# A change to a kernel

A Trainium2 kernel in raw Bass. Each change is traced through the code before it is run; then its result is given, and at the end why.

## The inputs

From the reference program:

~~~python
kernel_name = 'mk_sandwich_d1_jaxref_r8_d59c61'
~~~

The reference program's inputs, by name, type and shape:

~~~text
L0_attn_inputs: float32 [2, 1024, 128]
L0_attn_ln1_g: float32 [128]
L0_attn_ln1_b: float32 [128]
L0_attn_Wq: float32 [128, 16, 8]
L0_attn_Wk: float32 [128, 16, 8]
L0_attn_Wv: float32 [128, 16, 8]
L0_attn_Whq: float32 [16, 8, 32]
L0_attn_Whk: float32 [16, 8, 32]
L0_attn_Wo: float32 [16, 8, 128]
L0_attn_ln2_g: float32 [128]
L0_attn_ln2_b: float32 [128]
L0_attn_W1: float32 [128, 512]
L0_attn_b1: float32 [512]
L0_attn_W2: float32 [512, 128]
L0_attn_b2: float32 [128]
L0_ffn_ln1_w: float32 [4, 128]
L0_ffn_ln2_w: float32 [4, 128]
L0_ffn_wq: float32 [4, 128, 1024]
L0_ffn_wk: float32 [4, 128, 256]
L0_ffn_wv: float32 [4, 128, 256]
L0_ffn_wo: float32 [4, 1024, 128]
L0_ffn_wr: float32 [4, 128, 8]
L0_ffn_wg: float32 [4, 8, 128, 256]
L0_ffn_wu: float32 [4, 8, 128, 256]
L0_ffn_wd: float32 [4, 8, 256, 128]
~~~

## The kernel

This version passes the check below. Parts that the changes do not touch are left out, as marked.

~~~python
from contextlib import ExitStack
import numpy as np
import concourse.bass as bass
from concourse import mybir
F32 = mybir.dt.float32
F32R = mybir.dt.float32r
BF16 = mybir.dt.bfloat16
ALU = mybir.AluOpType
ACT = mybir.ActivationFunctionType
AX = mybir.AxisListType
P = 128
B, SEQ, D = 2, 1024, 128
TPB = SEQ // P
NT = B * TPB
H1, F1, NB, MLP = 16, 8, 32, 512
HG = 4
NG1 = H1 // HG
MCH = MLP // P
CLUSTER = 0.1
L, NH, NKV, HD, FF, E = 4, 16, 4, 64, 256, 8
GQ = NH // NKV
WE = 2 * FF + 2 * D
TRI = [t * (t + 1) // 2 for t in range(TPB + 1)]
NEG = -1.0e9
CH = 512
NCH = SEQ // CH
TPC = TPB // NCH
HEADS = NKV * B
WG = GQ * HD + 2 * HD
def max_pieces(t):
    keys = (t + 1) * P
    return [(h, k0, min(k0 + CH, keys)) for h in range(GQ) for k0 in range(0, keys, CH)]
PIECES = [sum(len(max_pieces(i)) for i in range(t)) for t in range(TPB + 1)]
N_MAX2 = PIECES[TPB]
N_MAXED = N_MAX2 + 1
N_RING = 4
def ring_order():
    order = [("P", 0, c, u) for c in range(NCH) for u in range(3)]
    for n in range(HEADS):
        for c in range(NCH):
            order += [("M", n, t, m) for t in range(c * TPC, (c + 1) * TPC) for m in range(len(max_pieces(t)))]
            order += [("J", n, c)]
            if n + 1 < HEADS:
                order += [("P", n + 1, c, u) for u in range(3)]
    return order
RING = ring_order()
SLOT = {item: i for i, item in enumerate(RING)}
assert len(RING) % N_RING == 0
STEPS = [(t, kt) for t in range(TPB) for kt in range(t + 1)]
# ... lines 50 to 52 left out
    for key, (_, after) in plan.items():
# ... lines 54 to 56 left out
    def seen(a, engine):
        if a[0] == engine or "land" in (a[0], engine):
            return end[a]
        return end[a] + handover + late * (a[0] == "tensor")
    def arrive(key):
        ready[key] = max([0] + [seen(a, key[0]) for a in plan[key][1]])
    def start(key):
        if key[0] == "land":
            return ready[key]
        before = order["tensor"][-1][0] if order["tensor"] else "S"
        turn = key[0] == "tensor" and narrow and (key[1][0] in narrow) != (before in narrow)
        return max(ready[key], free.get(key[0], 0) + switch * bool(turn))
# ... lines 69 to 84 left out
    def stage(engine, name, cost, *after):
        plan[engine, name] = (cost, [a for a in after if a])
# ... lines 87 to 116 left out
CLUSTER_PREPARE = cluster_order(False, True)
CLUSTER_BOTH = cluster_order(True, True)
CLUSTER_ATTEND = cluster_order(True, False)
def attention_order():
    plan = {}
    def stage(engine, name, cost, *after):
        plan[engine, name] = (cost, [a for a in after if a])
    def step(g):
        return (g // TRI[TPB], *STEPS[g % TRI[TPB]])
    for g in range(HEADS * TRI[TPB]):
        n, t, kt = step(g)
        T = n * TPB + t
        def back(engine, what, k):
            return (engine, (what, *step(g - k))) if g >= k else None
        def tile(engine, what, k):
            return (engine, (what, *divmod(T - k, TPB))) if T >= k else None
# ... lines 133 to 136 left out
        stage("gpsimd", ("S", n, t, kt), 1390 * (kt > 0), ("scalar", ("S", n, t, kt)), back("gpsimd", "S", 1),
              tile("tensor", "D", 2) if kt == 1 else None)
        stage("tensor", ("V", n, t, kt), 460, ("scalar", ("S", n, t, kt)), back("tensor", "V", 1),
              tile("vector", "O", 2) if kt == 0 else None, ("tensor", ("D", n, 0)) if t == 0 else None)
        if kt == t:
            stage("tensor", ("D", n, t), 500, ("scalar", ("S", n, 0, 0)) if t == 0 else ("gpsimd", ("S", n, t, t)),
# ... lines 143 to 146 left out
    for j in range(NT // 2):
        stage("tensor", ("W", j), 1300, ("scalar", ("W", j - 4)) if j >= 4 else None, ("tensor", ("W", j - 1)) if j else None,
              ("tensor", ("P", 0, j // 4, 2)))
        stage("scalar", ("W", j), 600, ("tensor", ("W", j)))
    last = {}
    def then(engine, name, cost, *after):
        kind = engine, name[0]
        stage(engine, name, cost, last.get(kind), *after)
        last[kind] = engine, name
    for i, item in enumerate(RING):
        what, n, *part = item
        free = RING[i - N_RING] if i >= N_RING else None
        turn = [("tensor", RING[i - 1]) if i else None, free and ("scalar" if free[0] == "J" else "vector", free)]
        if what == "P":
            c, u = part
            older = (n, c - 1) if c else (n - 1, NCH - 1) if n else None
            stage("tensor", item, 675, *turn)
            then("vector", item, 1400, ("tensor", item), older and (("gpsimd", ("L", *older, u)) if u < 2 else ("vector", ("K", *older))))
            then("gpsimd", ("A", n, c, u), 1320, ("land", ("R", n, c)))
            attended = ("tensor", ("S", n - B, *((TPC - 1, TPC - 1) if u < 2 and c == 0 else (TPB - 1, TPB - 1)))) if n >= B else None
            then("scalar", ("H", n, c, u), 640 * (1 + (u == 2)), ("gpsimd", ("A", n, c, u)), older and ("land", ("Q", *older)), attended)
            if u < 2:
                then("gpsimd", ("L", n, c, u), 1320, ("scalar", ("H", n, c, u)), older and ("land", ("Q", *older)))
                continue
            then("vector", ("K", n, c), 700, ("scalar", ("H", n, c, u)))
            stage("sync", ("R", n, c), 2500, ("vector", item), older and ("gpsimd", ("A", *older, 2)))
            stage("land", ("R", n, c), 3400, ("sync", ("R", n, c)))
            stage("sync", ("Q", n, c, 0), 3400, ("scalar", ("H", n, c, 1)))
            stage("sync", ("Q", n, c, 1), 2300, ("gpsimd", ("L", n, c, 1)), ("sync", ("Q", n, c, 0)))
            stage("land", ("Q", n, c), 4000, ("sync", ("Q", n, c, 1)))
        elif what == "M":
            t, m = part
            _, k0, k1 = max_pieces(t)[m]
            stage("tensor", item, max(200, (k1 - k0) / 2.3) + 100 * (k1 == (t + 1) * P), ("land", ("Q", n, t // TPC)),
                  ("vector", ("K", n, t // TPC)), *turn)
            then("vector", item, 80 + 1.04 * (k1 - k0), ("tensor", item), ("tensor", ("J", n - 1, t // TPC)) if n else None)
        else:
            c = part[0]
            if c:
                then("vector", ("X", n), 150, last["vector", "M"])
            stage("tensor", item, 200, ("vector", ("X", n)) if c else last["vector", "M"], *turn)
            then("scalar", item, 280, ("tensor", item), ("land", ("J", n - 1, c)) if n else None)
            stage("sync", item, 560, ("scalar", item), ("sync", ("J", *((n, 0) if c else (n - 1, 1)))) if n or c else None)
            stage("land", item, 1800, ("sync", item))
    return planned(plan, "WKHRQJAXLDOVSPM", 150, 150, "VD", 110)
LAYER = attention_order()
def ds(i, n=1):
    return bass.ds(i, n)
class Norm:
    def __init__(self, sem, name, kind, eps, src, out, turned=None):
        self.square = None
        self.kind, self.eps, self.src, self.out, self.turned = kind, eps, src, out, turned
        self.vec, self.act, self.ten = sem(name + "_vec"), sem(name + "_act"), sem(name + "_ten")
        self.centred = 6 if kind == "ln" else 0
        self.var_ready = self.centred + 5
        self.out_ready = self.centred + 10
        self.steps_vec = self.out_ready + (0 if turned is None else (8 if turned == "split" else 4))
        self.steps_act = 5 + (4 if turned == "split" else 0)
        self.steps_ten = 4 if turned else 0
    def full(self, c):
        return self.out_ready + ([1, 2, 4, 6][c] if self.turned == "split" else c + 1)
def program(nc, x_in, ln1_g, ln1_b, Wq, Wk, Wv, Whq, Whk, Wo, ln2_g, ln2_b, W1, b1, W2, b2,
            f_ln1, f_ln2, wq, wk, wv, wo, wr, wg, wu, wd, cos_in, sin_in, out):
    with ExitStack() as ctx:
        def sem(name):
            return ctx.enter_context(nc.semaphore(name))
        def sb(name, shape, dt=F32, where=ctx):
            return where.enter_context(nc.sbuf_tensor(name, shape, dt))
        psA = ctx.enter_context(nc.psum_tensor("psA", [P, 6, 512], F32))
        psS, psM = psA[:, 0:4, :], psA[:, 4:6, :]
        psO = [ctx.enter_context(nc.psum_tensor(f"psO{i}", [P, 512], F32)) for i in range(2)]
        psG, psC, acc = psA[:, 0:3, :], psA[:, 3, :], [psO[0][:, :], psO[1][:, :], psA[:, 4, :], psA[:, 5, :]]
        psS1, psM1 = psA[:, 0:3, :], psA[:, 3:6, :]
        ring = [psA[:, i, :] for i in range(2, 6)]
        spare = [psA[:, 0, :], psA[:, 1, :], psO[0][:, :], psO[1][:, :]]
        outer = sb("outer", [P, NT, D])
# ... lines 223 to 231 left out
        identb = sb("identb", [P, P], BF16)
# ... lines 233 to 272 left out
        bd = sb("bd", [P, 2, H1 * NB], where=around)
        smm = sb("smm", [P, 2, H1], where=around)
        sms = sb("sms", [P, 2, H1], where=around)
        smr = sb("smr", [P, 2, H1], where=around)
        around.close()
        qst.append(sb("qst_1", [P, HG, SEQ], F32R, where=first))
        kst.append(sb("kst_1", [P, HG, SEQ], F32R, where=first))
        w_up = bd[:, 0, :]
        w_dn = bd[:, 1, :].rearrange("p (c d) -> p c d", c=MCH)
        v32 = outer[:, :, :].rearrange("p (i t) (h f) -> p i t h f", i=2, h=HG)
        first.close()
        second = ExitStack()
        xh = sb("xh", [P, NT * P], F32R, where=second)
        xl = sb("xl", [P, NT * P], F32R, where=second)
        wah = sb("wah", [P, NKV, WG], F32R, where=second)
        wal = sb("wal", [P, NKV, WG], F32R, where=second)
        wvh = sb("wvh", [P, NKV * HD], F32R, where=second)
        wvl = sb("wvl", [P, NKV * HD], F32R, where=second)
        wos = sb("wos", [P, NKV, 2, D], where=second)
        cosT = sb("cosT", [P, SEQ], where=second)
        sinT = sb("sinT", [P, SEQ], where=second)
        maskq = sb("maskq", [P, P], BF16, where=second)
        maskk = sb("maskk", [P, P], BF16, where=second)
        ones64 = sb("ones64", [P, HD], where=second)
        qs2 = [sb(f"qs2_{b}", [P, NCH, GQ, CH], F32R, where=second) for b in range(B)]
        ks = [sb(f"ks_{b}", [P, 2, SEQ], F32R, where=second) for b in range(B)]
        vv = [outer[:, :, :].rearrange("p t d -> p (t d)").rearrange("p (t n) -> p t n", t=TPB),
              sb("vv_1", [P, TPB, NKV * HD], where=second)]
        mxp = sb("mxp", [P, 2, GQ * TPC], where=second)
        mxq = sb("mxq", [P, NCH, GQ * TPC], where=second)
        mrow2 = [sb(f"mrow2_{c}", [GQ * TPC, P], F32R, where=second) for c in range(NCH)]
        prob_only = ExitStack()
        prob = sb("prob", [P, 4, 512], where=prob_only)
        prob_only.close()
        weights_only = ExitStack()
        wst = sb("wst", [P, NKV, WG], where=weights_only)
        wvst = sb("wvst", [P, NKV * HD], where=weights_only)
        weights_only.close()
        prob_only = sb("prob_held", [P, 4, 512], where=second)
        psum_k = xw
        rden = sb("rden", [P, 256], where=second)
        att = sb("att", [P, 2, 256], where=second)
        wrs = sb("wrs", [P, E], where=second)
# ... lines 316 to 324 left out
        attn_only = ExitStack()
        ra = sb("ra", [P, 3, CH], where=attn_only)
        rb = sb("rb", [P, 3, CH], where=attn_only)
        rbp = sb("rbp", [P, 3, CH], where=attn_only)
        qs1 = [sb(f"qs1_{b}", [P, NCH, GQ, CH], F32R, where=attn_only) for b in range(B)]
        attn_only.close()
        halves = normed[:, :, :].rearrange("p t d -> p (t d)").bitcast(F32R).rearrange("p (a u n) -> p a u n", a=2, u=2)
# ... lines 332 to 350 left out
        kept = nc.dram_tensor("outer_kept", (P, NT * D), F32, kind="Internal").ap()
# ... lines 352 to 357 left out
        s_lg, s_sma, s_sme, s_smb = sem("logits_in_psum"), sem("cluster_max_off"), sem("cluster_exp"), sem("cluster_sum_inverted")
        s_smn = sem("cluster_normed")
        s_v32c, s_v32 = sem("v32_constants"), sem("v32_filled")
        s_tmc, s_tmh, s_tml = sem("stack1_constants"), sem("stack1_high"), sem("stack1_low")
        s_tt1, s_st, s_stv = sem("stacks1_turned"), sem("q_stack1_stored"), sem("k_stack1_stored")
        s_mm1, s_mr1, s_mt1, s_mc1 = sem("max1_scores"), sem("max1_taken"), sem("max1_turned"), sem("max1_copied")
        s_row, s_w2 = sem("max1_in_stack"), sem("mlp_weights_loaded")
        s_qk1, s_ex1, s_pv1 = sem("scores1"), sem("exp1"), sem("pv1")
        s_oc1, s_ot1, s_on1 = sem("out1_copied"), sem("out1_turned"), sem("out1_normed")
        s_a1t, s_a1s, s_wo1, s_wo1x = sem("attn1_turned"), sem("attn1_stored"), sem("wo1_in_psum"), sem("wo1_added")
        s_up1, s_re1, s_dn1, s_dx1 = sem("up1_in_psum"), sem("relu1"), sem("down1_in_psum"), sem("down1_added")
        s_r1, s_r2 = sem("outer1_updated"), sem("outer2_updated")
        s_cs2, s_cs1, s_c2l = sem("constants2_made"), sem("constants1_zeroed"), sem("constants2_loaded")
        s_aw, s_ew = sem("attention_weights_loaded"), sem("expert_weights_loaded")
        s_wsh, s_wsl = sem("attention_weights_high"), sem("attention_weights_low")
        s_ksp, s_tb, s_tbs = sem("outer_kept"), sem("tables_turned"), sem("tables_stored")
        s_vp, s_vs = sem("values_in_psum"), sem("values_stored")
        s_pj, s_rp, s_rot = sem("qk2_in_psum"), sem("rope_products"), sem("rope_halves_swapped")
        s_ad, s_hi, s_lo, s_kl, s_dup = sem("roped"), sem("stack2_high"), sem("q_stack2_low"), sem("k_stack2_low"), sem("stacks2_stored")
        s_ms, s_mr, s_jt, s_mc, s_rw = (sem("max2_scores"), sem("max2_taken"), sem("max2_turned"), sem("max2_copied"),
                                        sem("max2_in_stack"))
        s_qk, s_ex, s_su, s_pv = sem("scores2"), sem("exp2"), sem("probabilities_summed"), sem("pv2")
        s_dn, s_rd, s_at, s_wo, s_wx = (sem("denominator_in_psum"), sem("denominator_inverted"),
                                        sem("attention_normed"), sem("wo2_in_psum"), sem("wo2_added"))
        s_cl1, s_cl2 = sem("clipped_after_attention"), sem("clipped_after_experts")
        s_rl, s_rv, s_re = sem("router_logits_in_psum"), sem("router_steps"), sem("router_exp")
        s_eh, s_el = sem("expert_weights_high"), sem("expert_weights_low")
        s_gu, s_si, s_hf, s_hh, s_hl = (sem("gate_up_in_psum"), sem("silu"), sem("hidden_full"),
                                        sem("hidden_high"), sem("hidden_low"))
        s_cb, s_hc, s_se = sem("routing_weights_in_psum"), sem("hidden_weighted"), sem("expert_selected")
        s_cz = sem("routing_rows_zeroed")
        s_ct, s_cth, s_ctl = sem("routing_weights_turned"), sem("routing_weights_high"), sem("routing_weights_low")
        s_yd, s_yc, s_yt, s_yx = sem("down2_in_psum"), sem("experts_copied"), sem("experts_turned"), sem("experts_added")
        N_ROUTE = 19
        N_UNIT = 8
        AHEAD = 3
        PV_FREE = 2 * TPB + 2
        N_CS2 = 10 + E + 5
        def norm_vector(v, n, run=0, gain=None, bias=None, start=()):
            for s, value in start:
                v.wait_ge(s, value)
            base, k = run * n.steps_vec, 0
            abase, tbase = run * n.steps_act, run * n.steps_ten
            def done(ins):
                nonlocal k
                k += 1
                ins.then_inc(n.vec, 1)
            def own():
                v.wait_ge(n.vec, base + k)
            x = n.src
            if n.kind == "ln":
                done(nc.vector.tensor_reduce(tot[:, :], n.src[:, :, :], AX.X, ALU.add))
                own()
                done(nc.vector.tensor_scalar(mean[:, :], tot[:, :], 1.0 / D, None, ALU.mult))
                own()
                for c in range(4):
# ... lines 414 to 417 left out
            for c in range(4):
                v.wait_ge(n.act, abase + c + 1)
                done(nc.vector.tensor_reduce(vsum[:, 4 * c:4 * c + 4], n.square[:, 4 * c:4 * c + 4, :], AX.X, ALU.add))
            own()
            done(nc.vector.tensor_scalar(veps[:, :], vsum[:, :], 1.0 / D, n.eps, ALU.mult, ALU.add))
# ... lines 423 to 425 left out
            for c in range(4):
                ts = slice(4 * c, 4 * c + 4)
                done(nc.vector.tensor_tensor(n.out[:, ts, :], x[:, ts, :], rstd[:, ts].unsqueeze(2).broadcast_to([P, 4, D]), ALU.mult))
            def whole(c, dst):
                v.wait_ge(n.ten, tbase + c + 1)
                if bias is None:
                    done(nc.vector.tensor_scalar(dst, psM[:, c % 2, :], gain, None, ALU.mult))
                else:
                    done(nc.vector.tensor_scalar(dst, psM[:, c % 2, :], gain, bias, ALU.mult, ALU.add))
            def low(c):
                v.wait_ge(n.act, abase + 6 + c)
                done(nc.vector.tensor_tensor(xl[:, c * 512:(c + 1) * 512], xw[:, c % 2, :],
                                             xh[:, c * 512:(c + 1) * 512], ALU.subtract))
# ... lines 439 to 466 left out
        def norm_tensor(t, n, run=0):
            vbase = run * n.steps_vec
            for c in range(4):
                t.wait_ge(n.vec, vbase + n.out_ready - 3 + c)
                if c >= 2:
                    t.wait_ge(n.vec, vbase + n.full(c - 2))
                for i in range(4):
                    ins = nc.tensor.transpose(psM[:, c % 2, i * P:(i + 1) * P], normed[:, 4 * c + i, :], ident[:, :])
                ins.then_inc(n.ten, 1)
        block = ctx.enter_context(nc.Block())
        @block.sync
        def _(sp):
# ... lines 479 to 509 left out
            def expert_weights(l, e):
                sp.wait_ge(s_el, l * E + e + 1)
                sp.dma_start(est[:, 0:FF], wg[ds(l), ds(e), :, :].rearrange("a e d n -> (a e d) n")).then_inc(s_ew, 16)
                sp.dma_start(est[:, FF:2 * FF], wu[ds(l), ds(e), :, :].rearrange("a e d n -> (a e d) n")).then_inc(s_ew, 16)
                for f in range(2):
                    sp.dma_start(est[:, 2 * FF + f * D:2 * FF + (f + 1) * D],
                                 wd[ds(l), ds(e), f * P:(f + 1) * P, :].rearrange("a e p d -> (a e p) d")).then_inc(s_ew, 16)
            with sp.Fori(0, L) as l:
                sp.wait_ge(s_cl1, l + 1)
                sp.dma_start(wst[:, :, 0:GQ * HD], wq[ds(l), :, :].rearrange("a d (g n) -> (a d) g n", g=NKV)).then_inc(s_aw, 16)
                for j in range(2):
                    k0 = (GQ + j) * HD
                    sp.dma_start(wst[:, :, k0:k0 + HD], wk[ds(l), :, :].rearrange("a d (g n) -> (a d) g n", g=NKV)).then_inc(s_aw, 16)
                sp.dma_start(wvst[:, :], wv[ds(l), :, :].rearrange("a d n -> (a d) n")).then_inc(s_aw, 16)
                for g in range(NKV):
# ... lines 525 to 560 left out
        N_GAIN = 16 * (4 + 3)
        N_W1 = 16 * (2 * L + 2 + MCH + 2 * H1)
        N_AW = 16 * (5 + 4 * NKV)
        @block.gpsimd
        def _(g_):
            g = nc.gpsimd
            g_.sem_inc(s_su, 4)
            g_.sem_inc(s_hl, 4)
            g.memset(bd[:, :, :], 0.0).then_inc(s_const, 1)
            g.memset(ident[:, :], 0.0).then_inc(s_cs1, 1)
            g_.wait_ge(s_cs1, 1)
            g.affine_select(out=ident[:, :], in_=ident[:, :], compare_op=ALU.not_equal, fill=1.0, base=0,
                            pattern=[[-1, P]], channel_multiplier=1).then_inc(s_const, 1)
            g_.wait_ge(s_const, 2)
            g.tensor_scalar(identr[:, :], ident[:, :], 1.0, 1.0, ALU.mult, ALU.mult).then_inc(s_const, 1)
            g.memset(tmq[:, :, :, 96:104].bitcast(F32), 0.0).then_inc(s_tmc, 1)
            g.memset(tmk[:, :, :, 96:104].bitcast(F32), 1.0).then_inc(s_tmc, 1)
            g_.wait_ge(n0.vec, n0.centred)
            g.memset(outer[:, :, :], 0.0).then_inc(s_v32c, 1)
            g_.wait_ge(s_v32c, 1)
            g.memset(v32[:, :, :, :, F1:F1 + 1], 1.0).then_inc(s_v32c, 1)
            for u in range(2 * NT):
                dst = (qb, kb)[u // NT][:, u % NT, :].rearrange("p (h n) -> p h n", h=H1)
                g_.wait_ge(s_smb, 2 * u + 2)
                g.tensor_tensor(dst, dst, smr[:, u % 2, :].unsqueeze(2).broadcast_to([P, H1, NB]), ALU.mult).then_inc(s_smn, 1)
            g_.wait_ge(s_v32c, 2)
            g_.wait_ge(s_qkv_sb, NT)
            with g_.Fori(0, NG1) as gg:
                for b in range(B):
                    it = gg * B + b
                    g_.wait_ge(s_pv1, it * 2 * TPB + 2)
                    g.tensor_copy(v32[:, b, :, :, 0:F1],
                                  qkv[:, b * TPB:(b + 1) * TPB, ds(gg * (HG * F1) + 2 * P, HG * F1)]
                                  .rearrange("p t (h f) -> p t h f", h=HG)).then_inc(s_v32, 1)
            g_.wait_ge(s_r1, 1)
            g.memset(maskq[:, :], 0.0).then_inc(s_cs2, 1)
            g.memset(maskk[:, :], 0.0).then_inc(s_cs2, 1)
            g.memset(ones64[:, :], 1.0).then_inc(s_cs2, 1)
            g.memset(identb[:, :], 0.0).then_inc(s_cs2, 1)
            for b in range(B):
                g.memset(qs2[b][0:HD, :, :, :].bitcast(F32), 0.0).then_inc(s_cs2, 1)
                g.memset(ks[b][0:HD, 1, :].bitcast(F32), 0.0).then_inc(s_cs2, 1)
            g.memset(zeros[:, :].bitcast(F32), 0.0).then_inc(s_cs2, 1)
            g.tensor_tensor(selcol[:, :], ident[:, 0:E], ident[:, 32:32 + E], ALU.add).then_inc(s_cs2, 1)
            for e in range(E):
                g.memset(order[:, e:e + 1], float(E - e)).then_inc(s_cs2, 1)
            g_.wait_ge(s_cs2, 10 + E)
            g.affine_select(out=identb[:, :], in_=identb[:, :], compare_op=ALU.not_equal, fill=1.0, base=0,
                            pattern=[[-1, P]], channel_multiplier=1).then_inc(s_cs2, 1)
            g.affine_select(out=maskq[:, :], in_=maskq[:, :], compare_op=ALU.is_ge, fill=NEG, base=0,
                            pattern=[[-1, P]], channel_multiplier=1).then_inc(s_cs2, 1)
            g.affine_select(out=maskk[:, :], in_=maskk[:, :], compare_op=ALU.is_ge, fill=NEG, base=0,
                            pattern=[[1, P]], channel_multiplier=-1).then_inc(s_cs2, 1)
            for b in range(B):
                g.memset(ks[b][0:1, 1, :].bitcast(F32), 1.0).then_inc(s_cs2, 1)
            def ready(le, e, ee):
                g_.wait_ge(s_eh, le + 1)
                g.tensor_tensor(el[ee][:, :], est[:, :], eh[ee][:, :], ALU.subtract).then_inc(s_el, 1)
                g.tensor_copy(sel[:, ee, :], selcol[:, ds(e)].broadcast_to([P, P])).then_inc(s_se, 1)
            with g_.Fori(0, L) as l:
                ready(l * E, 0, 0)
                for what, n, *i in LAYER["gpsimd"]:
                    if what == "S":
                        t, kt = i
                        if kt < 1:
                            continue
                        it = l * HEADS + n
                        i = TRI[t] + kt
                        g_.wait_ge(s_ex, it * TRI[TPB] + i + 5)
                        if kt == 1:
                            g_.wait_ge(s_dn, it * TPB + t + 1)
# ... lines 632 to 635 left out
                        g.tensor_tensor(psum_k[:, t % 2, :], before, prob[:, i % 4, :],
                                        ALU.add).then_inc(s_su, 1 if kt > 1 else 2 + (t == 1))
                        continue
                    c, w = i
                    u = (l * HEADS + n) * NCH + c
                    if what == "A":
                        g_.wait_ge(s_rot, 64 * (u + 1))
                        g.tensor_tensor(ra[:, w, :], ra[:, w, :], rbp[:, w, :], ALU.add).then_inc(s_ad, 1)
                    elif what == "L":
                        g_.wait_ge(s_hi, 4 * u + w + 1)
# ... lines 646 to 649 left out
                nothing = zeros[:, :].unsqueeze(1).broadcast_to([P, NT, P])
                g.tensor_tensor(combT[:, :].rearrange("p (a n) -> p a n", a=NT), nothing, nothing, ALU.add).then_inc(s_cz, 1)
                def experts(ep, last):
                    for ee in range(2):
                        e = ep * 2 + ee
                        for i in range(N_UNIT):
                            n = (l * E + e) * N_UNIT + i
                            g_.wait_ge(s_hh, n + 5)
                            g.tensor_tensor(hidl[:, i % 4, :], hid[:, i % 4, :], hidh[:, i % 4, :], ALU.subtract).then_inc(s_hl, 1)
                            if i == 4 and not (last and ee == 1):
                                ready(l * E + e + 1, e + 1, 1 - ee)
# ... lines 661 to 664 left out
        def _(a):
# ... lines 666 to 678 left out
            for u in range(2 * NT):
                dst = (qb, kb)[u // NT][:, u % NT, :]
                a.wait_ge(s_sma, 2 * u + 2)
                act(dst, dst, ACT.Exp).then_inc(s_sme, 1)
            a.wait_ge(s_tmc, 2)
            a.wait_ge(s_smn, 2 * NT)
# ... lines 685 to 737 left out
            def split_high(le, ee):
                a.wait_ge(s_ew, 64 * le + 64)
                a.wait_ge(s_yd, N_UNIT * le + 4)
                act(eh[ee][:, :], est[:, :], ACT.Copy).then_inc(s_eh, 1)
            with a.Fori(0, L) as l:
# ... lines 743 to 748 left out
                for what, n, *i in LAYER["scalar"]:
# ... lines 750 to 764 left out
                    elif what == "J":
                        u, c = it * NCH + i[0], i[0]
                        a.wait_ge(s_jt, u + 1)
                        if n:
                            a.wait_ge(s_rw, 16 * (u - 1))
                        act(mrow2[c][:, :], ring[SLOT["J", n, c] % N_RING][0:GQ * TPC, 0:P], ACT.Copy, scale=-1.0).then_inc(s_mc, 1)
                    elif what == "H":
                        c, w = i
                        u, cs = it * NCH + c, slice(c * CH, (c + 1) * CH)
                        if n >= B and w:
                            a.wait_ge(s_qk, (it - B) * TRI[TPB] + (TRI[TPC] if w == 1 and c == 0 else TRI[TPB]))
                        a.wait_ge(s_ad, 3 * u + w + 1)
                        if w < 2:
# ... lines 778 to 780 left out
                        else:
                            act(ks[b][0:HD, 0, cs], ra[0:HD, 2, :], ACT.Copy).then_inc(s_hi, 1)
                            act(ks[b][HD:P, 1, cs], ra[HD:P, 2, :], ACT.Copy).then_inc(s_hi, 1)
                norm_scalar(a, n6, l, start=((s_cl1, l + 2),))
                a.wait_ge(s_rv, N_ROUTE * l + 3)
                act(rt[0][:, :, :], rt[0][:, :, :], ACT.Exp).then_inc(s_re, 1)
                def silu(n, i):
                    a.wait_ge(s_gu, n + 1)
                    a.wait_ge(s_hf, n + 1)
                    act(gate[:, i % 2, :], psG[:, 2 * i % 3, :], ACT.Silu).then_inc(s_si, 1)
                def experts(ep, last):
                    n0 = (l * (E // 2) + ep) * 2 * N_UNIT
                    for i in range(2 * N_UNIT):
                        if not (last and i == 2 * N_UNIT - 1):
                            silu(n0 + i + 1, (i + 1) % (2 * N_UNIT))
                        a.wait_ge(s_hc, n0 + i + 2)
                        a.wait_ge(s_yd, n0 + i + 9)
                        act(hidh[:, i % 4, :], hid[:, i % 4, :], ACT.Copy).then_inc(s_hh, 1)
                        if i % N_UNIT == 3 and not (last and i > N_UNIT):
                            le = (l * (E // 2) + ep) * 2 + i // N_UNIT
                            split_high(le + 1, 1 - i // N_UNIT)
# ... lines 802 to 814 left out
        def _(t_):
# ... lines 816 to 845 left out
            def heads(order, g, b, g_next, b_next):
                it, it_next = g * B + b, g_next * B + b_next
                for what, *i in order["tensor"]:
# ... lines 849 to 878 left out
                    elif what == "S":
                        n = i[0]
                        c, kt, h = n // (TPB * HG), n // HG % TPB, n % HG
                        if n == 0:
                            t_.wait_ge(s_row, 16 * it + 16)
                        t_.wait_ge(s_ex1, it * N_S1 + max(n + 1, 3))
                        mm(psS1[:, n % 3, :], kst[b][:, h, kt * P:(kt + 1) * P], qst[b][:, h, c * 512:(c + 1) * 512],
                           start=True, stop=True).then_inc(s_qk1, 1)
# ... lines 887 to 918 left out
            for c in range(4):
                t_.wait_ge(s_a1s, c + 1)
                for i in range(4):
                    T = 4 * c + i
# ... lines 923 to 925 left out
            def up1(c):
                t_.wait_ge(n2.vec, n2.full(c))
                for m in range(MCH):
                    n = c * MCH + m
                    if n >= 4:
                        t_.wait_ge(s_re1, n - 3)
                    mm(psS[:, n % 4, :], w_up[:, m * P:(m + 1) * P], xT[:, c * 512:(c + 1) * 512],
                       start=True, stop=True).then_inc(s_up1, 1)
# ... lines 934 to 948 left out
            for i in range(2):
# ... lines 950 to 952 left out
                ins.then_inc(s_tb, 1)
            t_.wait_ge(s_cs2, N_CS2)
            with t_.Fori(0, L) as l:
                norm_tensor(t_, n5, l)
                def vacant(item):
                    if SLOT[item] < N_RING:
                        return
                    what, n, *part = RING[SLOT[item] - N_RING]
                    it = l * HEADS + n
                    if what == "P":
                        t_.wait_ge(s_rp, 2 * (3 * (it * NCH + part[0]) + part[1] + 1))
                    elif what == "M":
                        t_.wait_ge(s_mr, it * N_MAXED + PIECES[part[0]] + part[1] + 1)
                    else:
                        t_.wait_ge(s_mc, it * NCH + part[0] + 1)
                def bank_of(item):
                    return ring[SLOT[item] % N_RING]
                def project(n, c, w):
                    g, b = n // B, n % B
                    xs = slice(b * SEQ + c * CH, b * SEQ + (c + 1) * CH)
                    ws = slice(w * P, (w + 1) * P)
                    vacant(("P", n, c, w))
                    dst = bank_of(("P", n, c, w))
                    mm(dst, wah[:, g, ws], xh[:, xs], start=True, stop=False)
                    mm(dst, wal[:, g, ws], xh[:, xs], start=False, stop=False)
                    mm(dst, wah[:, g, ws], xl[:, xs], start=False, stop=True).then_inc(s_pj, 1)
                def project_values(j):
                    if j >= 4:
                        t_.wait_ge(s_vs, NT // 2 * l + j - 3)
                    for k in range(2):
                        ts = slice((2 * j + k) * P, (2 * j + k + 1) * P)
                        dst = spare[j % 4][:, k * NKV * HD:(k + 1) * NKV * HD]
                        mm(dst, xh[:, ts], wvh[:, :], start=True, stop=False)
                        mm(dst, xh[:, ts], wvl[:, :], start=False, stop=False)
                        ins = mm(dst, xl[:, ts], wvh[:, :], start=False, stop=True)
                    ins.then_inc(s_vp, 1)
                def maximum(it, n, t, m):
                    c, b = t // TPC, n % B
                    if m == 0 and t % TPC == 0:
                        u = it * NCH + c
                        t_.wait_ge(s_dup, 96 * (u + 1))
                        t_.wait_ge(s_hi, 4 * u + 4)
                        t_.wait_ge(s_kl, u + 1)
                    vacant(("M", n, t, m))
                    bank = bank_of(("M", n, t, m))
                    h, k0, k1 = max_pieces(t)[m]
                    diagonal = k1 == (t + 1) * P
                    ins = mm(bank[:, 0:k1 - k0], qs1[b][:, c, h, t % TPC * P:(t % TPC + 1) * P], ks[b][:, 0, k0:k1],
                             start=True, stop=not diagonal)
                    if diagonal:
                        ins = mm(bank[:, k1 - k0 - P:k1 - k0], identb[:, :], maskq[:, :], start=False, stop=True)
                    ins.then_inc(s_ms, 1)
                def turn_maximum(it, n, c):
                    t_.wait_ge(s_mr, it * N_MAXED + (PIECES[TPC], N_MAXED)[c])
                    vacant(("J", n, c))
                    nc.tensor.transpose(bank_of(("J", n, c))[0:GQ * TPC, 0:P], mxq[:, c, :], ident[:, :]).then_inc(s_jt, 1)
                def scores2(it, t, kt, b):
                    i = TRI[t] + kt
                    c, qs = t // TPC, slice(t % TPC * P, (t % TPC + 1) * P)
                    if kt == 0:
                        t_.wait_ge(s_rw, 16 * (it * NCH + c + 1))
                    t_.wait_ge(s_ex, it * TRI[TPB] + i + 3)
                    tile = slice(kt * P, (kt + 1) * P)
                    mm(psS[:, i % 2, :], ks[b][:, 0, tile], qs1[b][:, c, :, qs], start=True, stop=False)
                    ins = mm(psS[:, i % 2, :], ks[b][:, 1, tile], qs2[b][:, c, :, qs], start=False, stop=(kt < t))
                    if kt == t:
                        ins = mm(psS[:, i % 2, :], identb[:, :], maskk[:, :].unsqueeze(1).broadcast_to([P, GQ, P]), start=False, stop=True)
                    ins.then_inc(s_qk, 1)
                def values(it, t, kt, g, b):
                    i = TRI[t] + kt
                    t_.wait_ge(s_ex, it * TRI[TPB] + i + 5)
                    if kt == 0:
                        t_.wait_ge(s_wx, it * TPB + t + 1)
                    for q in range(2):
                        ins = mm(psO[t % 2][q * HD:(q + 1) * HD, 0:256], vv[b][:, kt, g * HD:(g + 1) * HD], prob[:, i % 4, q * 256:(q + 1) * 256],
                                 start=(kt == 0), stop=(kt == t))
                    ins.then_inc(s_pv, 1)
                def denominator(it, t):
                    total = prob[:, 0, :] if t == 0 else psum_k[:, t % 2, :]
                    if t != 0:
                        t_.wait_ge(s_su, it * TRI[TPB] + (TRI[t] + t if t > 0 else -1) + 5)
                    else:
                        t_.wait_ge(s_ex, it * TRI[TPB] + 5)
                        t_.wait_ge(s_wx, it * TPB + 1)
                    for q in range(2):
                        ins = mm(psO[t % 2][q * HD:(q + 1) * HD, 256:512], ones64[:, :], total[:, q * 256:(q + 1) * 256],
                                 start=True, stop=True)
                    ins.then_inc(s_dn, 1)
                def out_projection(it, t, g):
                    t_.wait_ge(s_at, it * TPB + t + 2)
                    for i in range(2):
                        ins = mm(psO[t % 2][:, 0:D], att[:, t % 2, i * P:(i + 1) * P],
                                 wos[:, g, i, :], start=(i == 0), stop=(i == 1))
                    ins.then_inc(s_wo, 1)
# ... lines 1047 to 1077 left out
                def up2(ep, i):
# ... lines 1079 to 1092 left out
                    expand(psG[:, (2 * i + 1) % 3, :], ee, FF + f * P, cs).then_inc(s_gu, 1)
                def expand(dst, ee, w0, cs):
                    mm(dst, eh[ee][:, w0:w0 + P], xh[:, cs], start=True, stop=False)
                    mm(dst, eh[ee][:, w0:w0 + P], xl[:, cs], start=False, stop=False)
                    return mm(dst, el[ee][:, w0:w0 + P], xh[:, cs], start=False, stop=True)
                def weights(ep, i):
                    pair, i = l * (E // 2) + ep + i // (2 * N_UNIT), i % (2 * N_UNIT)
                    ee, c = i // N_UNIT, i // 2 % 4
                    if c == 0:
                        t_.wait_ge(s_se, pair * 2 + ee + 1)
                    t_.wait_ge(s_hc, pair * 2 * N_UNIT + i + 1)
                    mm(psC, sel[:, ee, :], combT[:, c * 512:(c + 1) * 512], start=True, stop=True).then_inc(s_cb, 1)
                def down2(ep, i):
                    n, ee, c, f = (l * (E // 2) + ep) * 2 * N_UNIT + i, i // N_UNIT, i // 2 % 4, i % 2
                    w0 = 2 * FF + f * D
                    t_.wait_ge(s_hl, n + 5)
                    mm(acc[c], eh[ee][:, w0:w0 + D], hidh[:, i % 4, :], start=False, stop=False, skip_group_check=True)
                    mm(acc[c], el[ee][:, w0:w0 + D], hidh[:, i % 4, :], start=False, stop=False, skip_group_check=True)
                    mm(acc[c], eh[ee][:, w0:w0 + D], hidl[:, i % 4, :], start=False, stop=True, skip_group_check=True).then_inc(s_yd, 1)
                def experts(ep, last):
                    for i in range(2 * N_UNIT):
                        more = i + AHEAD < (2 * N_UNIT if last else 3 * N_UNIT)
                        if more:
                            up2(ep, i + AHEAD)
                        down2(ep, i)
                        if more and (i + AHEAD) % 2 == 0:
                            weights(ep, i + AHEAD)
# ... lines 1120 to 1141 left out
        def _(v):
# ... lines 1143 to 1160 left out
            def off(u):
                dst = (qb, kb)[u // NT][:, u % NT, :].rearrange("p (h n) -> p h n", h=H1)
                lg = psO[u % 2][:, :].rearrange("p (h n) -> p h n", h=H1)
                v.wait_ge(s_lg, u + 1)
                vec.tensor_reduce(smm[:, u % 2, :], lg, AX.X, ALU.max).then_inc(s_sma, 1)
                v.wait_ge(s_sma, 2 * u + 1)
                vec.tensor_tensor(dst, lg, smm[:, u % 2, :].unsqueeze(2).broadcast_to([P, H1, NB]), ALU.subtract).then_inc(s_sma, 1)
            off(0)
            for u in range(2 * NT):
# ... lines 1170 to 1172 left out
                v.wait_ge(s_sme, u + 1)
                vec.tensor_reduce(sms[:, u % 2, :], dst, AX.X, ALU.add).then_inc(s_smb, 1)
                if u >= 2:
                    v.wait_ge(s_smn, u - 1)
# ... lines 1177 to 1179 left out
            def heads(order, g, b, g_next, b_next):
                it, it_next = g * B + b, g_next * B + b_next
                for what, *i in order["vector"]:
# ... lines 1183 to 1202 left out
                    elif what == "M":
# ... lines 1204 to 1206 left out
                        v.wait_ge(s_mm1, it_next * N_MAX1 + m + 1)
                        vec.tensor_reduce(mxp1[:, m // 2, m % 2:m % 2 + 1], psM1[:, (m + 1) % 3, :], AX.X, ALU.max).then_inc(s_mr1, 1)
                    elif what == "J":
                        v.wait_ge(s_mr1, it_next * (N_MAX1 + 1) + N_MAX1 + 1)
                        vec.tensor_tensor(mxq1[:, :], mxp1[:, :, 0], mxp1[:, :, 1], ALU.max).then_inc(s_mr1, 1)
                    elif what == "C":
                        c = i[0]
# ... lines 1214 to 1235 left out
            for c in range(4):
                v.wait_ge(s_wo1, c + 1)
                r = inner[:, 4 * c:4 * c + 4, :].rearrange("p t d -> p (t d)")
                vec.tensor_tensor(r, r, psS[:, c, :], ALU.add).then_inc(s_wo1x, 1)
            norm_vector(v, n2, 0, gcol[:, 2:3], gcol[:, 3:4], start=((s_wo1x, 4),))
            for c in range(4):
                v.wait_ge(s_dn1, c + 1)
                r = inner[:, 4 * c:4 * c + 4, :].rearrange("p t d -> p (t d)")
                vec.tensor_tensor(r, r, psO[c % 2][:, :], ALU.add).then_inc(s_dx1, 1)
            v.wait_ge(s_dx1, 4)
            vec.tensor_tensor(inner[:, :, :], inner[:, :, :], b2r[:, :].unsqueeze(1).broadcast_to([P, NT, D]), ALU.add).then_inc(s_dx1, 1)
            norm_vector(v, n3, start=((s_dx1, 5),))
            v.wait_ge(n3.vec, n3.steps_vec)
            v.wait_ge(s_x, 32)
            vec.tensor_tensor(outer[:, :, :], outer[:, :, :], normed[:, :, :], ALU.add).then_inc(s_r1, 1)
            norm_vector(v, n4, start=((s_r1, 1),))
            v.wait_ge(s_cs2, N_CS2)
            with v.Fori(0, L) as l:
                v.wait_ge(s_wsh, 3 * l + 3)
# ... lines 1255 to 1259 left out
                def normalise(it, t):
                    v.wait_ge(s_dn, it * TPB + t + 3)
                    if t == 0:
                        v.wait_ge(s_pv, it * TRI[TPB] + 5)
                    v.wait_ge(s_at, it * TPB + t + 1)
                    vec.reciprocal(rden[:, :], psO[t % 2][:, 256:512]).then_inc(s_rd, 1)
                    v.wait_ge(s_rd, it * TPB + t + 1)
                    vec.tensor_tensor(att[:, t % 2, :], psO[t % 2][:, 0:256], rden[:, :], ALU.mult).then_inc(s_at, 1)
                for what, n, *i in LAYER["vector"]:
# ... lines 1269 to 1271 left out
                    elif what == "O":
# ... lines 1273 to 1275 left out
                        T = b * TPB + t
                        vec.tensor_tensor(inner[:, T, :], inner[:, T, :], psO[t % 2][:, 0:D], ALU.add).then_inc(s_wx, 1)
                    elif what == "P":
                        c, w = i
                        u, cs = it * NCH + c, slice(c * CH, (c + 1) * CH)
                        v.wait_ge(s_pj, 3 * u + w + 1)
                        if n or c:
                            if w < 2:
                                v.wait_ge(s_lo, 2 * (u - 1) + w + 1)
                            else:
                                v.wait_ge(s_kl, u)
                        bank = ring[SLOT["P", n, c, w] % N_RING]
                        vec.tensor_tensor(rb[:, w, :], bank, sinT[:, cs], ALU.mult).then_inc(s_rp, 1)
                        vec.tensor_tensor(ra[:, w, :], bank, cosT[:, cs], ALU.mult).then_inc(s_rp, 1)
                    elif what == "K":
                        c = i[0]
                        u, cs = it * NCH + c, slice(c * CH, (c + 1) * CH)
                        v.wait_ge(s_hi, 4 * u + 4)
                        vec.tensor_tensor(ks[b][HD:P, 0, cs], ra[HD:P, 2, :], ks[b][HD:P, 1, cs], ALU.subtract).then_inc(s_kl, 1)
                    elif what == "M":
                        t, m = i
                        c, (h, k0, k1) = t // TPC, max_pieces(t)[m]
                        if m == 0 and t % TPC == 0:
                            if n:
                                v.wait_ge(s_jt, (it - 1) * NCH + c + 1)
                            if c:
                                v.wait_ge(s_mr, it * N_MAXED + PIECES[TPC])
                        v.wait_ge(s_ms, it * N_MAX2 + PIECES[t] + m + 1)
                        col = h * TPC + t % TPC
                        dst = mxp[:, k0 // CH, col:col + 1] if c else mxq[:, 0, col:col + 1]
                        vec.tensor_reduce(dst, ring[SLOT["M", n, t, m] % N_RING][:, 0:k1 - k0], AX.X, ALU.max).then_inc(s_mr, 1)
                    elif what == "X":
                        v.wait_ge(s_mr, it * N_MAXED + N_MAX2)
                        vec.tensor_tensor(mxq[:, 1, :], mxp[:, 0, :], mxp[:, 1, :], ALU.max).then_inc(s_mr, 1)
                v.wait_ge(s_wx, (l * NKV * B + NKV * B) * TPB + 2)
                vec.tensor_scalar(inner[:, :, :], inner[:, :, :], 100.0, -100.0, ALU.min, ALU.max).then_inc(s_cl1, 1)
                norm_vector(v, n6, l, fcol[:, ds(l + L)])
                k = 0
                def route(ins):
                    nonlocal k
                    k += 1
                    ins.then_inc(s_rv, 1)
                    if k < N_ROUTE:
                        v.wait_ge(s_rv, N_ROUTE * l + k)
                def over(x):
                    return x[:, :].unsqueeze(2).broadcast_to([P, NT, E])
                v.wait_ge(s_rl, l + 1)
                lg = rt[4][:, :, :]
                first_of = order[:, :].unsqueeze(1).broadcast_to([P, NT, E])
                route(vec.tensor_reduce(lg, psO[0][:, 0:NT * 2 * E].rearrange("p (t a e) -> p t e a", t=NT, a=2), AX.X, ALU.add))
                route(vec.tensor_reduce(r1[0][:, :], lg, AX.X, ALU.max))
                route(vec.tensor_tensor(rt[0][:, :, :], lg, over(r1[0]), ALU.subtract))
                v.wait_ge(s_re, l + 1)
                route(vec.tensor_reduce(r1[0][:, :], rt[0][:, :, :], AX.X, ALU.max))
                route(vec.tensor_tensor(rt[1][:, :, :], rt[0][:, :, :], over(r1[0]), ALU.is_equal))
                route(vec.tensor_tensor(rt[2][:, :, :], rt[1][:, :, :], first_of, ALU.mult))
                route(vec.tensor_reduce(r1[1][:, :], rt[2][:, :, :], AX.X, ALU.max))
                route(vec.tensor_tensor(rt[1][:, :, :], rt[2][:, :, :], over(r1[1]), ALU.is_equal))
                route(vec.scalar_tensor_tensor(out=rt[3][:, :, :], in0=rt[1][:, :, :], scalar=-2.0, in1=rt[0][:, :, :],
                                               op0=ALU.mult, op1=ALU.add))
                route(vec.tensor_reduce(r1[2][:, :], rt[3][:, :, :], AX.X, ALU.max))
                route(vec.tensor_tensor(rt[4][:, :, :], rt[3][:, :, :], over(r1[2]), ALU.is_equal))
                route(vec.tensor_tensor(rt[2][:, :, :], rt[4][:, :, :], first_of, ALU.mult))
                route(vec.tensor_reduce(r1[1][:, :], rt[2][:, :, :], AX.X, ALU.max))
                route(vec.tensor_tensor(rt[4][:, :, :], rt[2][:, :, :], over(r1[1]), ALU.is_equal))
                route(vec.tensor_tensor(rt[5][:, :, :], rt[1][:, :, :], rt[4][:, :, :], ALU.add))
                route(vec.tensor_tensor(rt[5][:, :, :], rt[5][:, :, :], rt[0][:, :, :], ALU.mult))
                route(vec.tensor_tensor(r1[3][:, :], r1[0][:, :], r1[2][:, :], ALU.add))
                route(vec.reciprocal(r1[3][:, :], r1[3][:, :]))
                route(vec.tensor_tensor(comb[:, :, :], rt[5][:, :, :], over(r1[3]), ALU.mult))
# ... lines 1346 to 1350 left out
                def experts(ep):
                    for i in range(2 * N_UNIT):
                        n = (l * (E // 2) + ep) * 2 * N_UNIT + i
                        v.wait_ge(s_si, n + 3)
                        v.wait_ge(s_hh, n + 1)
                        v.wait_ge(s_hl, n + 1)
                        vec.tensor_tensor(hid[:, i % 4, :], gate[:, i % 2, :], psG[:, (2 * i + 1) % 3, :], ALU.mult).then_inc(s_hf, 1)
                        v.wait_ge(s_hf, n + 3)
                        v.wait_ge(s_cb, (l * (E // 2) + ep) * N_UNIT + i // 2 + 1)
                        vec.tensor_tensor(hid[:, i % 4, :], hid[:, i % 4, :], psC, ALU.mult).then_inc(s_hc, 1)
                with v.Fori(0, E // 2) as ep:
                    experts(ep)
                for c in range(4):
                    v.wait_ge(s_yt, 4 * l + c + 1)
                    r = inner[:, 4 * c:4 * c + 4, :].rearrange("p t d -> p (t d)")
                    vec.tensor_tensor(r, r, psA[:, c, :], ALU.add).then_inc(s_yx, 1)
                v.wait_ge(s_yx, 4 * l + 4)
                vec.tensor_scalar(inner[:, :, :], inner[:, :, :], 100.0, -100.0, ALU.min, ALU.max).then_inc(s_cl2, 1)
            norm_vector(v, n7, start=((s_cl2, L + 1),))
            v.wait_ge(n7.vec, n7.steps_vec)
            v.wait_ge(s_x, 48)
            vec.tensor_tensor(outer[:, :, :], outer[:, :, :], normed[:, :, :], ALU.add).then_inc(s_r2, 1)
_INS = ["L0_attn_inputs", "L0_attn_ln1_g", "L0_attn_ln1_b", "L0_attn_Wq", "L0_attn_Wk", "L0_attn_Wv", "L0_attn_Whq",
        "L0_attn_Whk", "L0_attn_Wo", "L0_attn_ln2_g", "L0_attn_ln2_b", "L0_attn_W1", "L0_attn_b1", "L0_attn_W2",
        "L0_attn_b2", "L0_ffn_ln1_w", "L0_ffn_ln2_w", "L0_ffn_wq", "L0_ffn_wk", "L0_ffn_wv", "L0_ffn_wo", "L0_ffn_wr",
        "L0_ffn_wg", "L0_ffn_wu", "L0_ffn_wd"]
def rope_tables():
    inv = (1.0 / np.float32(10000.0) ** (np.arange(0, HD, 2, dtype=np.float32) / np.float32(HD))).astype(np.float32)
    f = np.arange(SEQ, dtype=np.float32)[:, None] * inv
    c, s = np.cos(f).astype(np.float32), np.sin(f).astype(np.float32)
    return np.concatenate([c, c], 1), np.concatenate([-s, s], 1)
def kernel(**inputs):
# ... lines 1383 to 1387 left out
    for name, a in [(n, inputs[n]) for n in _INS] + [("rope_cos", cos), ("rope_sin", sin)]:
        a = np.ascontiguousarray(a)
        arrays[f"in_{name}"] = a
        args.append(nc.dram_tensor(f"in_{name}", a.shape, mybir.dt.from_np(a.dtype), kind="ExternalInput").ap())
    args.append(nc.dram_tensor("out_0", (B, SEQ, D), F32, kind="ExternalOutput").ap())
# ... lines 1393 to 1396 left out
~~~

## The check

Each version is built for the chip and then run in the instruction-level simulator with its race detector on. The run must end, and the outputs must be finite and agree with the reference within bounds. A version can fail by a data race, a semaphore race, a deadlock, NaN or inf, wrong values, a read of memory that it has not written, or a refusal by the build. The simulator fills memory that was never written with NaN and refuses most reads of bytes that still belong to an earlier tile.

## Change 1, to the kernel above

~~~diff
--- before.py
+++ after.py
@@ -177,9 +177,9 @@
         elif what == "M":
             t, m = part
             _, k0, k1 = max_pieces(t)[m]
-            stage("tensor", item, max(200, (k1 - k0) / 2.3) + 100 * (k1 == (t + 1) * P), ("land", ("Q", n, t // TPC)),
+            stage("tensor", item, max(200, (k1 - k0) / 2.3), ("land", ("Q", n, t // TPC)),
                   ("vector", ("K", n, t // TPC)), *turn)
-            then("vector", item, 80 + 1.04 * (k1 - k0), ("tensor", item), ("tensor", ("J", n - 1, t // TPC)) if n else None)
+            then("vector", item, 80 + 1.04 * (k1 - k0) + 100 * (k1 == (t + 1) * P), ("tensor", item), ("tensor", ("J", n - 1, t // TPC)) if n else None)
         else:
             c = part[0]
             if c:
@@ -291,7 +291,7 @@
         wos = sb("wos", [P, NKV, 2, D], where=second)
         cosT = sb("cosT", [P, SEQ], where=second)
         sinT = sb("sinT", [P, SEQ], where=second)
-        maskq = sb("maskq", [P, P], BF16, where=second)
+        maskd = sb("maskd", [P, CH], where=second)
         maskk = sb("maskk", [P, P], BF16, where=second)
         ones64 = sb("ones64", [P, HD], where=second)
         qs2 = [sb(f"qs2_{b}", [P, NCH, GQ, CH], F32R, where=second) for b in range(B)]
@@ -376,6 +376,7 @@
         s_ad, s_hi, s_lo, s_kl, s_dup = sem("roped"), sem("stack2_high"), sem("q_stack2_low"), sem("k_stack2_low"), sem("stacks2_stored")
         s_ms, s_mr, s_jt, s_mc, s_rw = (sem("max2_scores"), sem("max2_taken"), sem("max2_turned"), sem("max2_copied"),
                                         sem("max2_in_stack"))
+        s_dg = sem("diagonal_scores_seen")
         s_qk, s_ex, s_su, s_pv = sem("scores2"), sem("exp2"), sem("probabilities_summed"), sem("pv2")
         s_dn, s_rd, s_at, s_wo, s_wx = (sem("denominator_in_psum"), sem("denominator_inverted"),
                                         sem("attention_normed"), sem("wo2_in_psum"), sem("wo2_added"))
@@ -593,7 +594,7 @@
                                   qkv[:, b * TPB:(b + 1) * TPB, ds(gg * (HG * F1) + 2 * P, HG * F1)]
                                   .rearrange("p t (h f) -> p t h f", h=HG)).then_inc(s_v32, 1)
             g_.wait_ge(s_r1, 1)
-            g.memset(maskq[:, :], 0.0).then_inc(s_cs2, 1)
+            g.memset(maskd[:, :], 0.0).then_inc(s_cs2, 1)
             g.memset(maskk[:, :], 0.0).then_inc(s_cs2, 1)
             g.memset(ones64[:, :], 1.0).then_inc(s_cs2, 1)
             g.memset(identb[:, :], 0.0).then_inc(s_cs2, 1)
@@ -607,7 +608,7 @@
             g_.wait_ge(s_cs2, 10 + E)
             g.affine_select(out=identb[:, :], in_=identb[:, :], compare_op=ALU.not_equal, fill=1.0, base=0,
                             pattern=[[-1, P]], channel_multiplier=1).then_inc(s_cs2, 1)
-            g.affine_select(out=maskq[:, :], in_=maskq[:, :], compare_op=ALU.is_ge, fill=NEG, base=0,
+            g.affine_select(out=maskd[:, CH - P:CH], in_=maskd[:, CH - P:CH], compare_op=ALU.is_ge, fill=NEG, base=0,
                             pattern=[[-1, P]], channel_multiplier=1).then_inc(s_cs2, 1)
             g.affine_select(out=maskk[:, :], in_=maskk[:, :], compare_op=ALU.is_ge, fill=NEG, base=0,
                             pattern=[[1, P]], channel_multiplier=-1).then_inc(s_cs2, 1)
@@ -996,12 +997,8 @@
                     vacant(("M", n, t, m))
                     bank = bank_of(("M", n, t, m))
                     h, k0, k1 = max_pieces(t)[m]
-                    diagonal = k1 == (t + 1) * P
-                    ins = mm(bank[:, 0:k1 - k0], qs1[b][:, c, h, t % TPC * P:(t % TPC + 1) * P], ks[b][:, 0, k0:k1],
-                             start=True, stop=not diagonal)
-                    if diagonal:
-                        ins = mm(bank[:, k1 - k0 - P:k1 - k0], identb[:, :], maskq[:, :], start=False, stop=True)
-                    ins.then_inc(s_ms, 1)
+                    mm(bank[:, 0:k1 - k0], qs1[b][:, c, h, t % TPC * P:(t % TPC + 1) * P], ks[b][:, 0, k0:k1],
+                       start=True, stop=True).then_inc(s_ms, 1)
                 def turn_maximum(it, n, c):
                     t_.wait_ge(s_mr, it * N_MAXED + (PIECES[TPC], N_MAXED)[c])
                     vacant(("J", n, c))
@@ -1303,7 +1300,13 @@
                         v.wait_ge(s_ms, it * N_MAX2 + PIECES[t] + m + 1)
                         col = h * TPC + t % TPC
                         dst = mxp[:, k0 // CH, col:col + 1] if c else mxq[:, 0, col:col + 1]
-                        vec.tensor_reduce(dst, ring[SLOT["M", n, t, m] % N_RING][:, 0:k1 - k0], AX.X, ALU.max).then_inc(s_mr, 1)
+                        scores = ring[SLOT["M", n, t, m] % N_RING][:, 0:k1 - k0]
+                        if k1 == (t + 1) * P:
+                            v.sem_inc(s_dg, 1)
+                            vec.tensor_tensor_reduce(scores, scores, maskd[:, CH - (k1 - k0):CH], 1.0, 3 * NEG,
+                                                     ALU.add, ALU.max, dst).then_inc(s_mr, 1)
+                        else:
+                            vec.tensor_reduce(dst, scores, AX.X, ALU.max).then_inc(s_mr, 1)
                     elif what == "X":
                         v.wait_ge(s_mr, it * N_MAXED + N_MAX2)
                         vec.tensor_tensor(mxq[:, 1, :], mxp[:, 0, :], mxp[:, 1, :], ALU.max).then_inc(s_mr, 1)
~~~

### Trace

1. Hunks in order.
   - `attention_order`, item "M": the planned cost of 100 for a diagonal piece moves from tensor to vector. This feeds `planned` and so the `LAYER` orders.
   - SBUF: `maskq` [P,P] BF16 (256 B per partition) becomes `maskd` [P,CH] F32 (2048 B), in `second`.
   - A new semaphore, `s_dg`.
   - gpsimd: the memset and the `affine_select` now target `maskd`, the select on columns 384:512.
   - tensor `maximum`: the identb/maskq matmul is removed and one matmul carries `s_ms`.
   - vector "M": diagonal pieces issue `v.sem_inc(s_dg, 1)` and a `tensor_tensor_reduce` that writes `scores` in PSUM and `dst` in SBUF. Other pieces keep the reduce.

2. Is the mask aligned? A diagonal piece has `k1 == (t + 1) * P`.
   - t=0: piece 0..128, width 128, slice `maskd[:, 384:512]`, all triangle.
   - t=3: 0..512, width 512, slice 0:512, with triangle over keys 384..511, which is tile 3.
   - t=4: pieces 0..512 (k1=512, not 640, so plain reduce) and 512..640 (width 128, slice 384:512).
   - t=7: second piece 512..1024, width 512, triangle over keys 896..1023.
   
   The old matmul added to `bank[:, k1 - k0 - P:k1 - k0]`, the same last 128 columns. The pattern `[[-1, P]]` with multiplier 1 keeps query p >= key j and fills NEG elsewhere, unchanged. Columns 0:384 stay 0.0. The mask equals the old one.

3. Who writes `maskd` before its first read? The memset increments `s_cs2` as one of 10+E. The count is four memsets, two per batch over two batches (8), zeros (9), selcol (10), then E. gpsimd waits `s_cs2, 10 + E`, which needs every one of them, so the select on `maskd` follows its memset. Three selects and two ks memsets give 5 more, matching `N_CS2 = 10 + E + 5`. The vector reader is new here: before this change only tensor read the mask. Vector executes `v.wait_ge(s_cs2, N_CS2)` before `v.Fori(0, L)`, and that line closes it. No printed use of the name `maskq` remains.

4. Does the reduction give the same maximum? The sum is score + mask in fp32, then max, seeded by 3*NEG = -3e9. The smallest masked value is near -1e9, and each row has at least its own diagonal key at mask 0, so the seed never wins. The argument order out, in0, in1, scale, scalar, op0, op1, accumulator fits the call; 1.0 and 3*NEG occupy scale and seed. With c=1, `mxp[:, 0]` receives the plain piece and `mxp[:, 1]` the diagonal one for every column h*4 + t%4. With c=0, `mxq[:, 0, col]` gets each single piece. Coverage is whole.

5. Are the operands legal? in0 is PSUM fp32 and in1 is SBUF fp32. The Trainium skill's PSUM page permits one PSUM tensor input per vector instruction and 4-byte writes to PSUM. Output and in0 are the identical range, 1:1, with no shifted overlap. Start partitions are all 0, so the two-quadrant rule has nothing to catch. The accumulator is fp32 [P,1]. Width is at most 512, inside one bank.

6. Is the new PSUM write ordered against tensor? Vector first waits `s_ms, it * N_MAX2 + PIECES[t] + m + 1`. For it=0, t=0, m=0 that is 1, incremented by the only matmul writing the piece. After removal each piece still increments `s_ms` exactly once: four for t=0, eight for t=7, so the totals hold. The next user of the bank, four ring items later, runs `vacant`, which waits `s_mr, it * N_MAXED + PIECES[part[0]] + part[1] + 1`. The increment sits on the `tensor_tensor_reduce`, once per piece. It covers the PSUM write as it covered the read. A J item taking the slot also calls `vacant`; a P item likewise.

7. What of the last items of a head and of a layer? The X step waits `it * N_MAXED + N_MAX2`, and `turn_maximum` for c=1 waits `N_MAXED`, so all in-place writes are complete before the last J is transposed. For c=0 it waits `PIECES[TPC]` = 16, matching four tiles of four pieces. Between layers, slots under `N_RING` skip `vacant`, but tensor passed the last J after all `s_mr` increments, so the banks have no pending vector write.

8. Do `mxq` and `mxp` gain a hazard? The accumulator is written after the main part of the instruction. X reads `mxp` only after its `s_mr` wait, and the c=1 start for the next head waits `s_jt` and `s_mr, it * N_MAXED + PIECES[TPC]`. For `mxp` reuse, the previous X is already complete: the wait on `s_jt` for c=1 follows tensor's wait on `N_MAXED`. Different columns are written by neighbours, so no neighbour overwrites another.

9. What does `v.sem_inc(s_dg, 1)` do? It stands between the `s_ms` wait and the engine instruction. A queue incrementing a semaphore alone raises a completion worry: the skill's PSUM page warns that a sequencer increment is no completion signal. Yet no printed line waits on `s_dg`, so nothing relies on it. It counts 32 per head, 256 per layer, 1024 in all. The preceding wait stays ahead of it in program order, so the engine instruction is still dispatched after the wait.

10. Do the removed matmuls drop an ordering? No wait went with them. `identb` is still used with `maskk` in `scores2`. `start=True, stop=True` on the remaining matmul overwrites the columns that it addresses in its bank; no group stays open.

11. Can the altered cost make a bad order? The dependency lists of `stage` and `then` for "M" are untouched, and only numbers change. Orders on tensor and vector may move, for instance a V or S stage relative to M. `planned` is left out (partly left out), as is part of `attention_order`. The printed waits are indexed by item rather than by position, and ring items stay chained through `RING[i - 1]`. No cycle follows from the printed lines.

12. Space: growth is 1792 B per partition, and later `second` buffers move up by that much. The printed `second` set is 16384 (xh, xl) + 12288 (wah, wal) + 2048 + 4096 (wos) + 8192 (tables) + 2048 (maskd) + 512 + 32768 (qs2) + 16384 (ks) + 8192 (vv_1) + 256 + 1024 + 8192 (prob) + 1024 + 2048 + 32 = 115488 B. `attn_only` adds 18432 + 32768 = 51200, giving 166688 B. `outer`, `normed`, `inner` and other buffers come on top, several with left-out declarations, against about 212992 B usable. The total cannot be formed. It is plausibly a tight fit, so a refusal remains possible but is not shown.

13. Does the shift uncover early writes into the first phase's memory? gpsimd fills moved buffers only after `g_.wait_ge(s_r1, 1)`. The weight DMAs wait `s_cl1, l + 1`, and the first layer's stand behind sync's own `wait_ge(s_r1, 1)`. The loads of the constants are left out.

14. Weighing: mask values, counts, operand legality and reuse of banks all close. The riskiest new access is the in-place PSUM write of `scores` by vector, closed by `vacant`'s wait on `s_mr`. What remains is the unformed SBUF total, then the unseen planner. The forecast is that the version passes, with a refusal for space as the main alternative.

Verdict before the run: it passes the check (chance of passing: 73 in 100).

### Result

The version passed the check. It also gave the right result on a Trainium2 chip.

## Why change 1 passed

A near version failed with a data race:

~~~text
RaceCondition: Single-core race (core 0)
WRITE(masked) without proper synchronization with prior op WRITE(masked) which is DVE instruction #1161, but this WRITE is only synchronized with DVE instructions through #1158.
Prior Instruction I-18732 : DVE TENSOR_TENSOR_REDUCE_ADD_MAX wait:S[max2_scores]>=R[DVE_tmp_18729] out=[dt.float32@masked_set:[[1024, 128], [1, 128]], dt.float32@mxq_set:[[32, 128], [1, 1]]] in=[dt.float32@psA_set+2048:[[3072, 128], [1, 128]], dt.float32@maskd_set+384:[[512, 128], [1, 128]], -3000000000, 1] isa_opcode=174 verify=True op_name=TENSOR_TENSOR_REDUCE_ADD_MAX rd1_en=True subdim=0 shape=CustomDveShape.TTSS imm2=0.0 row=1 perf_max=0 stateful=False 
[cut]
~~~

From that version to this one:

~~~diff
--- before.py
+++ after.py
@@ -293,5 +293,4 @@
         sinT = sb("sinT", [P, SEQ], where=second)
         maskd = sb("maskd", [P, CH], where=second)
-        masked = sb("masked", [P, 2, CH], where=second)
         maskk = sb("maskk", [P, P], BF16, where=second)
         ones64 = sb("ones64", [P, HD], where=second)
@@ -378,4 +377,5 @@
         s_ms, s_mr, s_jt, s_mc, s_rw = (sem("max2_scores"), sem("max2_taken"), sem("max2_turned"), sem("max2_copied"),
                                         sem("max2_in_stack"))
+        s_dg = sem("diagonal_scores_seen")
         s_qk, s_ex, s_su, s_pv = sem("scores2"), sem("exp2"), sem("probabilities_summed"), sem("pv2")
         s_dn, s_rd, s_at, s_wo, s_wx = (sem("denominator_in_psum"), sem("denominator_inverted"),
@@ -1303,5 +1303,6 @@
                         scores = ring[SLOT["M", n, t, m] % N_RING][:, 0:k1 - k0]
                         if k1 == (t + 1) * P:
-                            vec.tensor_tensor_reduce(masked[:, m % 2, 0:k1 - k0], scores, maskd[:, CH - (k1 - k0):CH], 1.0, 3 * NEG,
+                            v.sem_inc(s_dg, 1)
+                            vec.tensor_tensor_reduce(scores, scores, maskd[:, CH - (k1 - k0):CH], 1.0, 3 * NEG,
                                                      ALU.add, ALU.max, dst).then_inc(s_mr, 1)
                         else:
~~~

The riskiest access is the new in-place write: `vec.tensor_tensor_reduce(scores, scores, maskd[...])` writes a PSUM bank that tensor and later vector pieces reuse. A bank returns after `N_RING = 4` ring items. In head 0, piece t=0, m=0 has slot 6, so `ring[2]`, as the message's `psA_set+2048` confirms. Slot 10 is t=1, m=0. Its matmul first passes `vacant`, which waits `s_mr` for 1, and vector then waits `s_ms` for 5. So the earlier vector write is complete before tensor overwrites the bank and before vector writes it again. Mask data is covered by `v.wait_ge(s_cs2, N_CS2)`.

The near version wrote the unneeded result to `masked[:, m % 2, ...]`, which returns after two pieces. The ring wait for t=0, m=2 (slot 8) concerns slot 4, a P item, so nothing proves piece m=0 complete. The message names the prior write, I-18732, DVE #1161, with synchronization only through #1158. The second write is not printed; it is likely m=2. The rule is that two vector writes to the same bytes need a completion wait or an explicit drain, not queue order. Writing into `scores` gives the discarded output the ring's existing protection. `s_dg` has no printed waiter and orders nothing by the printed code.

The trace in hindsight. The forecast was right. Step 6 decided it: the bank's next user waits `s_mr`, which the new instruction increments, and vector waits `s_ms` before it writes. It frames this against tensor and leaves the vector-to-vector order implicit. The pass settles the SBUF total that step 12 could not form, the operand form in step 5, and the new order in step 11, which rested on the left-out `planned`. Step 12's "plausibly a tight fit" was a guess, and step 13 rested partly on left-out constant loads.

To carry over. When a fused vector reduction gains an output nobody reads, check the reuse distance of that output against the completion waits that reach it. A two-deep scratch is not protected by a four-deep ring, while writing into the ring's own bank is.
